# Startup reorder: hidden-weight split done per bank, first tile's second layer placed in spare columns of the second accumulator, first tiles' matmul order rearranged

A Trainium2 kernel in raw Bass, reviewed for correctness before it was run.

## The reference

~~~python
import numpy as np
import jax
import jax.numpy as jnp
def _softmax(x, axis=-1):
    return jax.nn.softmax(x, axis=axis)
def _gelu(x):
    return jax.nn.gelu(x, approximate=True)
def _silu(x):
    return jax.nn.silu(x)
def _sigmoid(x):
    return jax.nn.sigmoid(x)
def _layernorm(x, axis=-1, eps=1e-05):
    m = jnp.mean(x, axis=axis, keepdims=True)
    v = jnp.var(x, axis=axis, keepdims=True)
    return (x - m) / jnp.sqrt(v + eps)
def _scatter_add(tgt, idx, src, axis=0):
    return tgt.at[idx].add(src)
def _segment_sum(src, seg, n):
    return jax.ops.segment_sum(src, seg, n)
kernel_name = 'mk_rec_standalone_d1_rec_r8_ae1365'
def setup_inputs(seed: int=0):
    np.random.seed(seed)
    _w = jnp.asarray
    def _rec_inputs():
        import jax
        import jax.numpy as jnp
        _rk = jax.random.key(seed)
        r_interactions = jnp.stack([jax.random.randint(jax.random.fold_in(jax.random.fold_in(_rk, 1), 0), (2048,), 1, 9997, jnp.int32), jax.random.randint(jax.random.fold_in(jax.random.fold_in(_rk, 1), 1), (2048,), 7, 1250, jnp.int32)], axis=1)
        return r_interactions
    r_interactions = _rec_inputs()
    def _L0_rec_setup():
        import jax, jax.numpy as jnp
        import numpy as np
        NUM_USERS = 12500
        NUM_ITEMS = 1250
        USER_DIM = 32
        ITEM_DIM = 32
        H1 = 128
        H2 = 128
        BATCH = 512
        key = jax.random.key(seed)
        ks = jax.random.split(key, 10)
        interactions = jax.random.randint(ks[0], (BATCH, 2), 0, NUM_ITEMS, dtype=jnp.int64)
        users_emb_w = jax.random.normal(ks[1], (NUM_USERS, USER_DIM), dtype=jnp.float32)
        items_emb_w = jax.random.normal(ks[2], (NUM_ITEMS, ITEM_DIM), dtype=jnp.float32)
        d_in = USER_DIM + ITEM_DIM
        w1 = jax.random.normal(ks[3], (H1, d_in), dtype=jnp.float32) / np.sqrt(d_in)
        b1 = jnp.zeros((H1,), dtype=jnp.float32)
        w2 = jax.random.normal(ks[4], (H2, H1), dtype=jnp.float32) / np.sqrt(H1)
        b2 = jnp.zeros((H2,), dtype=jnp.float32)
        head_in = NUM_ITEMS + H2
        w_head = jax.random.normal(ks[5], (NUM_ITEMS, head_in), dtype=jnp.float32) / np.sqrt(head_in)
        b_head = jnp.zeros((NUM_ITEMS,), dtype=jnp.float32)
        return {'interactions': interactions, 'users_emb_w': users_emb_w, 'items_emb_w': items_emb_w, 'w1': w1, 'b1': b1, 'w2': w2, 'b2': b2, 'w_head': w_head, 'b_head': b_head}
    _L0_rec_all = _L0_rec_setup()
    _L0_rec_in = {k: v for k, v in _L0_rec_all.items() if k in ('users_emb_w', 'items_emb_w', 'w1', 'b1', 'w2', 'b2', 'w_head', 'b_head')}
    del _L0_rec_all
    return {'r_interactions': r_interactions, 'L0_rec_users_emb_w': _L0_rec_in['users_emb_w'], 'L0_rec_items_emb_w': _L0_rec_in['items_emb_w'], 'L0_rec_w1': _L0_rec_in['w1'], 'L0_rec_b1': _L0_rec_in['b1'], 'L0_rec_w2': _L0_rec_in['w2'], 'L0_rec_b2': _L0_rec_in['b2'], 'L0_rec_w_head': _L0_rec_in['w_head'], 'L0_rec_b_head': _L0_rec_in['b_head']}
def reference(r_interactions, L0_rec_users_emb_w, L0_rec_items_emb_w, L0_rec_w1, L0_rec_b1, L0_rec_w2, L0_rec_b2, L0_rec_w_head, L0_rec_b_head):
    import jax
    import jax.numpy as jnp
    def _L0_rec_ref(interactions, users_emb_w, items_emb_w, w1, b1, w2, b2, w_head, b_head):
        import jax, jax.numpy as jnp
        import numpy as np
        NUM_USERS = 12500
        NUM_ITEMS = 1250
        USER_DIM = 32
        ITEM_DIM = 32
        H1 = 128
        H2 = 128
        BATCH = 512
        users = interactions[:, 0]
        items = interactions[:, 1]
        all_embed = jnp.concatenate([users_emb_w[users], items_emb_w[items]], axis=1)
        h = jax.nn.relu(all_embed @ w1.T + b1)
        h = jax.nn.relu(h @ w2.T + b2)
        cross = jax.nn.one_hot(items, NUM_ITEMS, dtype=h.dtype)
        head_in = jnp.concatenate([cross, h], axis=1)
        return jax.nn.sigmoid(head_in @ w_head.T + b_head)
    y = _L0_rec_ref(r_interactions, L0_rec_users_emb_w, L0_rec_items_emb_w, L0_rec_w1, L0_rec_b1, L0_rec_w2, L0_rec_b2, L0_rec_w_head, L0_rec_b_head)
    return y
_drawn_inputs = setup_inputs
def setup_inputs(seed=0):
    import zlib
    import numpy as np
    out = dict(_drawn_inputs(seed))
    spreads = {'L0_rec_b1': (0.0, 0.8), 'L0_rec_b2': (0.0, 0.762), 'L0_rec_b_head': (0.0, 0.1)}
    factors = {}
    for name, (base, spread) in spreads.items():
        noise = np.random.default_rng([zlib.crc32(name.encode()), seed]).standard_normal(out[name].shape)
        drawn = base * np.exp(spread * noise) if base else spread * noise
        out[name] = jnp.asarray(drawn.astype(out[name].dtype))
    for name, factor in factors.items():
        out[name] = (out[name] * factor).astype(out[name].dtype)
    return out
~~~

## The kernel before

This version passed the check below.

~~~python
from contextlib import ExitStack
import concourse.bass as bass
from concourse import mybir
P = 128
BANK = 512
SLOTS = 2
IN_FLIGHT = 4
WARM = 6
HALVED = tuple(range(1, 15))
STORED_WHOLE = (9, 10, 11, 12, 13)
ALU = mybir.AluOpType
ACT = mybir.ActivationFunctionType
F32 = mybir.dt.float32
F32R = mybir.dt.float32r
I32 = mybir.dt.int32
def rec_head_kernel(nc, pairs, user_rows, item_rows, w1T, b1, w2T, b2, w_hiddenT, b_head, out):
    B = pairs.shape[0]
    UD = user_rows.shape[1]
    K1, H1 = w1T.shape
    H2, N = w_hiddenT.shape
    ID = K1 - UD
    ITEM_ROW = ID + N
    ROW = UD + ITEM_ROW
    TILES = B // P
    LAST = TILES - 1
    BP = 10
    BC = N // BP
    chunks = [(c, min(BANK, N - c)) for c in range(0, N, BANK)]
    halves = [(0, N // 2), (N // 2, N - N // 2)]
    BANKS = len(chunks)
    parts = [halves if t in HALVED else chunks for t in range(TILES)]
    stores = [[(0, N)] if t in STORED_WHOLE else parts[t] for t in range(TILES)]
    def parts_until(t):
        return sum(len(p) for p in parts[:t + 1])
    assert B % P == 0 and H1 == P and H2 == P and 2 * K1 == P and item_rows.shape[1] == ITEM_ROW
    assert BP * BC == N and TILES > IN_FLIGHT
    pairs_v = pairs.rearrange("(p t) c -> p (t c)", p=P)
    out_v = out.rearrange("(p t) n -> p (t n)", p=P)
    bias_v = b_head.rearrange("(p c) -> p c", p=BP)
    with ExitStack() as ctx:
        def sb(name, shape, dt):
            return ctx.enter_context(nc.sbuf_tensor(name, shape, dt))
        def psum(name, shape, dt):
            return ctx.enter_context(nc.psum_tensor(name, shape, dt))
        def sem(name):
            return ctx.enter_context(nc.semaphore(name))
        rows = sb("rows", [P, TILES * ROW], F32)
        idx = sb("idx", [P, TILES * 2], I32)
        ident = sb("ident", [P, P], F32)
        w1T_f = sb("w1T_f", [2 * K1, H1], F32)
        w1T_hi = sb("w1T_hi", [2 * K1, H1], F32R)
        w1T_lo = sb("w1T_lo", [2 * K1, H1], F32R)
        w2T_sb = sb("w2T_sb", [H1, H2], F32)
        b1_sb = sb("b1_sb", [H1, 1], F32)
        b2_sb = sb("b2_sb", [H2, 1], F32)
        w_hid_f = sb("w_hid_f", [H2, N], F32)
        w_hid_hi = sb("w_hid_hi", [H2, N], F32R)
        w_hid_lo = sb("w_hid_lo", [H2, N], F32R)
        bias_f = sb("bias_f", [BP, BC], F32)
        bias_hi = sb("bias_hi", [BP, BC], F32R)
        bias_lo = sb("bias_lo", [BP, BC], F32R)
        bias_parts = sb("bias_parts", [P, N], F32R)
        bias_sel = sb("bias_sel", [P, P], F32R)
        warm = sb("warm", [P, 1], F32)
        warm_pe = sb("warm_pe", [P, BANK], F32)
        emb = sb("emb", [P, 2 * K1], F32)
        embT = sb("embT", [2 * K1, P], F32R)
        h1T = sb("h1T", [H1, P], F32)
        h2T_f = sb("h2T_f", [H2, P], F32)
        h2T_hi = [sb(f"h2T_hi{s}", [H2, P], F32R) for s in range(SLOTS)]
        h2T_lo = [sb(f"h2T_lo{s}", [H2, P], F32R) for s in range(SLOTS)]
        acc = [psum(f"acc{s}", [P, BANKS * BANK], F32) for s in range(SLOTS)]
        ps_x = psum("ps_x", [P, BANK], F32)
        ps_h = psum("ps_h", [P, BANK], F32)
        s_idx = sem("s_idx")
        s_w1 = sem("s_w1")
        s_w2 = sem("s_w2")
        s_b12 = sem("s_b12")
        s_hidden = sem("s_hidden")
        s_bhead = sem("s_bhead")
        s_rows = [sem(f"s_rows{t}") for t in range(TILES)]
        s_zero = sem("s_zero")
        s_ident = sem("s_ident")
        s_const = sem("s_const")
        s_warm_pe = sem("s_warm_pe")
        s_hid_hi = sem("s_hid_hi")
        s_hid_f = sem("s_hid_f")
        s_hid_lo = sem("s_hid_lo")
        s_bias_split = sem("s_bias_split")
        s_bias_row = sem("s_bias_row")
        s_w1_parts = sem("s_w1_parts")
        s_emb_hi = sem("s_emb_hi")
        s_emb = sem("s_emb")
        s_xT = sem("s_xT")
        s_embT = sem("s_embT")
        s_l1 = sem("s_l1")
        s_h1 = sem("s_h1")
        s_l2 = sem("s_l2")
        s_h2_hi = sem("s_h2_hi")
        s_h2 = sem("s_h2")
        s_h2_lo = sem("s_h2_lo")
        s_acc = sem("s_acc")
        s_sum = sem("s_sum")
        s_prob = sem("s_prob")
        s_out = sem("s_out")
        s_bank_acc = sem("s_bank_acc")
        def embedding(t):
            return rows[:, t * ROW:t * ROW + K1]
        def logits(t, c=0, n=N):
            return rows[:, t * ROW + K1 + c:t * ROW + K1 + c + n]
        block = ctx.enter_context(nc.Block())
        @block.sync
        def _(sp):
            sp.dma_start(idx[:], pairs_v).then_inc(s_idx, 16)
            sp.dma_start(bias_f[:], bias_v).then_inc(s_bhead, 16)
            sp.wait_ge(s_const, 3)
            sp.wait_ge(s_bias_split, 2)
            for r, part in enumerate((bias_hi, bias_lo)):
                sp.dma_start(bias_parts[r:r + 1, :].bitcast(F32).rearrange("a (p c) -> a p c", p=BP),
                             part[:].bitcast(F32)).then_inc(s_bias_row, 16)
            for t in range(TILES):
                for i, (c, n) in enumerate(stores[t][:-1] if t == LAST else stores[t]):
                    sp.wait_ge(s_prob, parts_until(t) if t in STORED_WHOLE else parts_until(t - 1) + i + 1)
                    sp.dma_start(out_v[:, t * N + c:t * N + c + n], logits(t, c, n)).then_inc(s_out, 16)
            sp.wait_ge(s_out, 16 * sum(len(s) for s in stores))
        @block.gpsimd
        def _(pool):
            nc.gpsimd.memset(ident[:], 0.0).then_inc(s_zero, 1)
            pool.wait_ge(s_zero, 1)
            nc.gpsimd.affine_select(out=ident[:], in_=ident[:], compare_op=ALU.not_equal, fill=1.0, base=0,
                                    pattern=[[-1, P]], channel_multiplier=1).then_inc(s_ident, 1)
            pool.wait_ge(s_idx, 16)
            for t in range(TILES):
                if t >= IN_FLIGHT:
                    pool.wait_ge(s_rows[t - IN_FLIGHT], 32)
                at = t * ROW
                nc.gpsimd.indirect_dma_start(
                    out=rows[:, at + UD:at + ROW], out_offset=None, in_=item_rows,
                    in_offset=bass.IndirectOffsetOnAxis(ap=idx[:, 2 * t + 1:2 * t + 2], axis=0),
                ).then_inc(s_rows[t], 16)
                nc.gpsimd.indirect_dma_start(
                    out=rows[:, at:at + UD], out_offset=None, in_=user_rows,
                    in_offset=bass.IndirectOffsetOnAxis(ap=idx[:, 2 * t:2 * t + 1], axis=0),
                ).then_inc(s_rows[t], 16)
        @block.vector
        def _(dve):
            nc.vector.memset(warm_pe[:], 0.0).then_inc(s_warm_pe, 1)
            nc.vector.memset(warm[:], 0.0).then_inc(s_const, 1)
            nc.vector.memset(bias_sel[:].bitcast(F32), 0.0).then_inc(s_const, 1)
            nc.vector.memset(bias_parts[:].bitcast(F32), 0.0).then_inc(s_const, 1)
            dve.wait_ge(s_const, 3)
            nc.vector.memset(bias_sel[0:2, :].bitcast(F32), 1.0).then_inc(s_const, 1)
            dve.wait_ge(s_bhead, 16)
            nc.vector.tensor_copy(bias_hi[:], bias_f[:]).then_inc(s_bias_split, 1)
            dve.wait_ge(s_bias_split, 1)
            nc.vector.tensor_tensor(bias_lo[:], bias_f[:], bias_hi[:].bitcast(F32),
                                    ALU.subtract).then_inc(s_bias_split, 1)
            dve.wait_ge(s_w1, 32)
            nc.vector.tensor_copy(w1T_hi[:], w1T_f[:]).then_inc(s_w1_parts, 1)
            dve.wait_ge(s_w1_parts, 1)
            nc.vector.tensor_tensor(w1T_lo[:], w1T_f[:], w1T_hi[:].bitcast(F32), ALU.subtract).then_inc(s_w1_parts, 1)
            def split_hidden():
                dve.wait_ge(s_hid_hi, 1)
                dve.wait_ge(s_hid_f, 1)
                nc.vector.tensor_tensor(w_hid_lo[:], acc[1][:, 0:N], w_hid_hi[:].bitcast(F32),
                                        ALU.subtract).then_inc(s_hid_lo, 1)
            def split_emb(t):
                dve.wait_ge(s_rows[t], 32)
                if t >= 1:
                    dve.wait_ge(s_xT, t)
                nc.vector.tensor_copy(emb[:, 0:K1].bitcast(F32R), embedding(t)).then_inc(s_emb_hi, 1)
                dve.wait_ge(s_emb_hi, t + 1)
                nc.vector.tensor_tensor(emb[:, K1:2 * K1], embedding(t), emb[:, 0:K1], ALU.subtract).then_inc(s_emb, 1)
            def copy_embT(t):
                dve.wait_ge(s_xT, t + 1)
                nc.vector.tensor_copy(embT[:], ps_x[:, 0:P]).then_inc(s_embT, 1)
            def split_h2(t):
                dve.wait_ge(s_h2, t + 1)
                nc.vector.tensor_tensor(h2T_lo[t % SLOTS][:], h2T_f[:], h2T_hi[t % SLOTS][:].bitcast(F32),
                                        ALU.subtract).then_inc(s_h2_lo, 1)
            def add_rows(t):
                for i in range(len(parts[t])):
                    add_part(t, i)
            def add_part(t, i):
                c, n = parts[t][i]
                if t == 0:
                    dve.wait_ge(s_bank_acc, i + 1)
                elif t == LAST:
                    dve.wait_ge(s_bank_acc, BANKS + i + 1)
                else:
                    dve.wait_ge(s_acc, t)
                nc.vector.tensor_tensor(logits(t, c, n), acc[t % SLOTS][:, c:c + n], logits(t, c, n),
                                        ALU.add).then_inc(s_sum, 1)
            split_emb(0)
            copy_embT(0)
            split_hidden()
            split_emb(1)
            copy_embT(1)
            split_h2(0)
            split_emb(2)
            add_part(0, 0)
            copy_embT(2)
            add_part(0, 1)
            add_part(0, 2)
            split_h2(1)
            for t in range(1, LAST):
                if t >= 2:
                    add_rows(t - 1)
                if t + 2 < TILES:
                    split_emb(t + 2)
                    copy_embT(t + 2)
                split_h2(t + 1)
            add_rows(LAST - 1)
            add_rows(LAST)
        @block.scalar
        def _(act):
            for half in range(2):
                act.dma_start(w1T_f[half * K1:(half + 1) * K1, :], w1T).then_inc(s_w1, 16)
            act.dma_start(w2T_sb[:], w2T).then_inc(s_w2, 16)
            act.dma_start(w_hid_f[:], w_hiddenT).then_inc(s_hidden, 16)
            act.dma_start(b1_sb[:], b1.rearrange("(p a) -> p a", a=1)).then_inc(s_b12, 16)
            act.dma_start(b2_sb[:], b2.rearrange("(p a) -> p a", a=1)).then_inc(s_b12, 16)
            act.wait_ge(s_const, 1)
            nc.scalar.activation(warm[:], warm[:], ACT.Sigmoid)
            act.wait_ge(s_hidden, 16)
            nc.scalar.activation(w_hid_hi[:], w_hid_f[:], ACT.Copy).then_inc(s_hid_hi, 1)
            nc.scalar.activation(acc[1][:, 0:N], w_hid_f[:], ACT.Copy).then_inc(s_hid_f, 1)
            def relu_1(t):
                act.wait_ge(s_l1, t + 1)
                nc.scalar.activation(h1T[:], ps_h[:, 0:P], ACT.Relu, bias=b1_sb[:]).then_inc(s_h1, 1)
            def relu_2(t):
                act.wait_ge(s_l2, t + 1)
                nc.scalar.activation(h2T_hi[t % SLOTS][:], ps_h[:, P:2 * P], ACT.Relu,
                                     bias=b2_sb[:]).then_inc(s_h2_hi, 1)
                if t >= 1:
                    act.wait_ge(s_h2_lo, t)
                nc.scalar.activation(h2T_f[:], ps_h[:, P:2 * P], ACT.Relu, bias=b2_sb[:]).then_inc(s_h2, 1)
            def sigmoid(t, i):
                c, n = parts[t][i]
                act.wait_ge(s_sum, parts_until(t - 1) + i + 1)
                nc.scalar.activation(logits(t, c, n), logits(t, c, n), ACT.Sigmoid).then_inc(s_prob, 1)
            act.wait_ge(s_b12, 32)
            relu_1(0)
            relu_2(0)
            relu_1(1)
            sigmoid(0, 0)
            relu_2(1)
            relu_1(2)
            sigmoid(0, 1)
            relu_2(2)
            sigmoid(0, 2)
            for t in range(2, LAST):
                relu_1(t + 1)
                sigmoid(t - 1, 0)
                relu_2(t + 1)
                sigmoid(t - 1, 1)
            for t in range(LAST - 1, TILES):
                for i in range(len(parts[t])):
                    sigmoid(t, i)
            c, n = parts[LAST][-1]
            act.wait_ge(s_prob, parts_until(LAST))
            act.dma_start(out_v[:, LAST * N + c:LAST * N + c + n], logits(LAST, c, n)).then_inc(s_out, 16)
        @block.tensor
        def _(pe):
            def transpose(t):
                pe.wait_ge(s_emb, t + 1)
                nc.tensor.transpose(ps_x[:, 0:P], emb[:], ident[:]).then_inc(s_xT, 1)
            def layer_1(t):
                pe.wait_ge(s_embT, t + 1)
                if t >= 1:
                    pe.wait_ge(s_h2, t)
                nc.tensor.matmul(ps_h[:, 0:P], w1T_hi[:], embT[:], start=True, stop=False)
                nc.tensor.matmul(ps_h[:, 0:P], w1T_lo[:], embT[:], start=False, stop=True).then_inc(s_l1, 1)
            def layer_2(t):
                pe.wait_ge(s_h1, t + 1)
                nc.tensor.matmul(ps_h[:, P:2 * P], w2T_sb[:], h1T[:], start=True, stop=True).then_inc(s_l2, 1)
            def one_pass(t, h, w, first, end):
                for c, n in chunks:
                    last = nc.tensor.matmul(acc[t % SLOTS][:, c:c + n], h, w[:, c:c + n], start=first, stop=end)
                return last
            def bias_pass(t):
                if t == 1:
                    pe.wait_ge(s_hid_lo, 1)
                if t >= SLOTS:
                    pe.wait_ge(s_sum, parts_until(t - SLOTS))
                one_pass(t, bias_sel[:], bias_parts, True, False)
            def hi_pass(t):
                pe.wait_ge(s_h2_hi, t + 1)
                one_pass(t, h2T_hi[t % SLOTS][:], w_hid_hi, False, False)
            def hi_lo_pass(t):
                one_pass(t, h2T_hi[t % SLOTS][:], w_hid_lo, False, False)
            def lo_pass(t):
                pe.wait_ge(s_h2_lo, t + 1)
                one_pass(t, h2T_lo[t % SLOTS][:], w_hid_hi, False, True).then_inc(s_acc, 1)
            def bank_head(t, i):
                s = t % SLOTS
                c, n = chunks[i]
                if t == LAST:
                    pe.wait_ge(s_sum, parts_until(t - SLOTS))
                    nc.tensor.matmul(acc[s][:, c:c + n], bias_sel[:], bias_parts[:, c:c + n], start=True, stop=False)
                pe.wait_ge(s_h2_hi, t + 1)
                nc.tensor.matmul(acc[s][:, c:c + n], h2T_hi[s][:], w_hid_hi[:, c:c + n], start=False, stop=False)
                nc.tensor.matmul(acc[s][:, c:c + n], h2T_hi[s][:], w_hid_lo[:, c:c + n], start=False, stop=False)
                pe.wait_ge(s_h2_lo, t + 1)
                nc.tensor.matmul(acc[s][:, c:c + n], h2T_lo[s][:], w_hid_hi[:, c:c + n],
                                 start=False, stop=True).then_inc(s_bank_acc, 1)
            pe.wait_ge(s_warm_pe, 1)
            for _ in range(WARM):
                nc.tensor.matmul(ps_x[:], warm_pe[:, 0:P], warm_pe[:], start=True, stop=True)
            pe.wait_ge(s_ident, 1)
            transpose(0)
            pe.wait_ge(s_const, 4)
            pe.wait_ge(s_bias_row, 32)
            bias_pass(0)
            pe.wait_ge(s_w1_parts, 2)
            layer_1(0)
            pe.wait_ge(s_w2, 16)
            layer_2(0)
            bias_pass(1)
            transpose(1)
            bank_head(0, 0)
            layer_1(1)
            bank_head(0, 1)
            transpose(2)
            layer_2(1)
            bank_head(0, 2)
            for t in range(1, LAST):
                if t >= SLOTS:
                    bias_pass(t)
                layer_1(t + 1)
                hi_pass(t)
                layer_2(t + 1)
                hi_lo_pass(t)
                if t + 2 < TILES:
                    transpose(t + 2)
                lo_pass(t)
            bank_head(LAST, 0)
            bank_head(LAST, 1)
            bank_head(LAST, 2)
def kernel(r_interactions, L0_rec_users_emb_w, L0_rec_items_emb_w, L0_rec_w1, L0_rec_b1, L0_rec_w2, L0_rec_b2,
           L0_rec_w_head, L0_rec_b_head):
    import numpy as np
    import concourse.bacc as bacc
    from concourse.bass_utils import run_bass_kernel_spmd
    n_items = L0_rec_w_head.shape[0]
    head = np.asarray(L0_rec_w_head)
    arrays = {
        "pairs": np.asarray(r_interactions),
        "user_rows": np.asarray(L0_rec_users_emb_w),
        "item_rows": np.concatenate([np.asarray(L0_rec_items_emb_w), head[:, :n_items].T], axis=1),
        "w1T": np.asarray(L0_rec_w1).T,
        "b1": np.asarray(L0_rec_b1),
        "w2T": np.asarray(L0_rec_w2).T,
        "b2": np.asarray(L0_rec_b2),
        "w_hiddenT": head[:, n_items:].T,
        "b_head": np.asarray(L0_rec_b_head),
    }
    arrays = {name: np.ascontiguousarray(a) for name, a in arrays.items()}
    nc = bacc.Bacc("TRN2", target_bir_lowering=False, num_devices=1)
    args = [nc.dram_tensor(name, a.shape, mybir.dt.from_np(a.dtype), kind="ExternalInput").ap()
            for name, a in arrays.items()]
    args.append(nc.dram_tensor("probs", (r_interactions.shape[0], n_items), F32, kind="ExternalOutput").ap())
    rec_head_kernel(nc, *args)
    r = run_bass_kernel_spmd(nc, [arrays], core_ids=[0])
    return r.results[0]["probs"]
~~~

## The change

The change shortens the startup of the recommender head. The hidden head weights are rounded, copied and split chunk by chunk, so that ScalarE and VectorE overlap instead of each working on all 1250 columns at once. Tile 0's second-layer result goes to the unused last 128 columns of `acc[1]` instead of `ps_h`, so `layer_1(1)` need not wait until tile 0's second ReLU has finished. TensorE's bias pass for tile 1 is issued in two pieces around `layer_2(0)`, and `relu_2(1)` moves ahead of the first sigmoid.

~~~diff
--- before.py
+++ after.py
@@ -27,14 +27,15 @@
     BC = N // BP
     chunks = [(c, min(BANK, N - c)) for c in range(0, N, BANK)]
     halves = [(0, N // 2), (N // 2, N - N // 2)]
     BANKS = len(chunks)
+    SPARE = BANKS * BANK - P
     parts = [halves if t in HALVED else chunks for t in range(TILES)]
     stores = [[(0, N)] if t in STORED_WHOLE else parts[t] for t in range(TILES)]
     def parts_until(t):
         return sum(len(p) for p in parts[:t + 1])
     assert B % P == 0 and H1 == P and H2 == P and 2 * K1 == P and item_rows.shape[1] == ITEM_ROW
-    assert BP * BC == N and TILES > IN_FLIGHT
+    assert BP * BC == N and TILES > IN_FLIGHT and SPARE >= N
     pairs_v = pairs.rearrange("(p t) c -> p (t c)", p=P)
     out_v = out.rearrange("(p t) n -> p (t n)", p=P)
     bias_v = b_head.rearrange("(p c) -> p c", p=BP)
     with ExitStack() as ctx:
@@ -103,8 +104,10 @@
         s_sum = sem("s_sum")
         s_prob = sem("s_prob")
         s_out = sem("s_out")
         s_bank_acc = sem("s_bank_acc")
+        def second_layer(t):
+            return acc[1][:, SPARE:SPARE + P] if t == 0 else ps_h[:, P:2 * P]
         def embedding(t):
             return rows[:, t * ROW:t * ROW + K1]
         def logits(t, c=0, n=N):
             return rows[:, t * ROW + K1 + c:t * ROW + K1 + c + n]
@@ -158,12 +161,13 @@
             dve.wait_ge(s_w1, 32)
             nc.vector.tensor_copy(w1T_hi[:], w1T_f[:]).then_inc(s_w1_parts, 1)
             dve.wait_ge(s_w1_parts, 1)
             nc.vector.tensor_tensor(w1T_lo[:], w1T_f[:], w1T_hi[:].bitcast(F32), ALU.subtract).then_inc(s_w1_parts, 1)
-            def split_hidden():
-                dve.wait_ge(s_hid_hi, 1)
-                dve.wait_ge(s_hid_f, 1)
-                nc.vector.tensor_tensor(w_hid_lo[:], acc[1][:, 0:N], w_hid_hi[:].bitcast(F32),
+            def split_hidden(i):
+                c, n = chunks[i]
+                dve.wait_ge(s_hid_hi, i + 1)
+                dve.wait_ge(s_hid_f, i + 1)
+                nc.vector.tensor_tensor(w_hid_lo[:, c:c + n], acc[1][:, c:c + n], w_hid_hi[:, c:c + n].bitcast(F32),
                                         ALU.subtract).then_inc(s_hid_lo, 1)
             def split_emb(t):
                 dve.wait_ge(s_rows[t], 32)
                 if t >= 1:
@@ -190,11 +194,13 @@
                 else:
                     dve.wait_ge(s_acc, t)
                 nc.vector.tensor_tensor(logits(t, c, n), acc[t % SLOTS][:, c:c + n], logits(t, c, n),
                                         ALU.add).then_inc(s_sum, 1)
+            split_hidden(0)
+            split_hidden(1)
             split_emb(0)
+            split_hidden(2)
             copy_embT(0)
-            split_hidden()
             split_emb(1)
             copy_embT(1)
             split_h2(0)
             split_emb(2)
@@ -222,30 +228,31 @@
             act.dma_start(b2_sb[:], b2.rearrange("(p a) -> p a", a=1)).then_inc(s_b12, 16)
             act.wait_ge(s_const, 1)
             nc.scalar.activation(warm[:], warm[:], ACT.Sigmoid)
             act.wait_ge(s_hidden, 16)
-            nc.scalar.activation(w_hid_hi[:], w_hid_f[:], ACT.Copy).then_inc(s_hid_hi, 1)
-            nc.scalar.activation(acc[1][:, 0:N], w_hid_f[:], ACT.Copy).then_inc(s_hid_f, 1)
+            for c, n in chunks:
+                nc.scalar.activation(w_hid_hi[:, c:c + n], w_hid_f[:, c:c + n], ACT.Copy).then_inc(s_hid_hi, 1)
+                nc.scalar.activation(acc[1][:, c:c + n], w_hid_f[:, c:c + n], ACT.Copy).then_inc(s_hid_f, 1)
             def relu_1(t):
                 act.wait_ge(s_l1, t + 1)
                 nc.scalar.activation(h1T[:], ps_h[:, 0:P], ACT.Relu, bias=b1_sb[:]).then_inc(s_h1, 1)
             def relu_2(t):
                 act.wait_ge(s_l2, t + 1)
-                nc.scalar.activation(h2T_hi[t % SLOTS][:], ps_h[:, P:2 * P], ACT.Relu,
+                nc.scalar.activation(h2T_hi[t % SLOTS][:], second_layer(t), ACT.Relu,
                                      bias=b2_sb[:]).then_inc(s_h2_hi, 1)
                 if t >= 1:
                     act.wait_ge(s_h2_lo, t)
-                nc.scalar.activation(h2T_f[:], ps_h[:, P:2 * P], ACT.Relu, bias=b2_sb[:]).then_inc(s_h2, 1)
+                nc.scalar.activation(h2T_f[:], second_layer(t), ACT.Relu, bias=b2_sb[:]).then_inc(s_h2, 1)
             def sigmoid(t, i):
                 c, n = parts[t][i]
                 act.wait_ge(s_sum, parts_until(t - 1) + i + 1)
                 nc.scalar.activation(logits(t, c, n), logits(t, c, n), ACT.Sigmoid).then_inc(s_prob, 1)
             act.wait_ge(s_b12, 32)
             relu_1(0)
             relu_2(0)
             relu_1(1)
+            relu_2(1)
             sigmoid(0, 0)
-            relu_2(1)
             relu_1(2)
             sigmoid(0, 1)
             relu_2(2)
             sigmoid(0, 2)
@@ -266,25 +273,27 @@
                 pe.wait_ge(s_emb, t + 1)
                 nc.tensor.transpose(ps_x[:, 0:P], emb[:], ident[:]).then_inc(s_xT, 1)
             def layer_1(t):
                 pe.wait_ge(s_embT, t + 1)
-                if t >= 1:
+                if t == 1:
+                    pe.wait_ge(s_h1, t)
+                elif t > 1:
                     pe.wait_ge(s_h2, t)
                 nc.tensor.matmul(ps_h[:, 0:P], w1T_hi[:], embT[:], start=True, stop=False)
                 nc.tensor.matmul(ps_h[:, 0:P], w1T_lo[:], embT[:], start=False, stop=True).then_inc(s_l1, 1)
             def layer_2(t):
                 pe.wait_ge(s_h1, t + 1)
-                nc.tensor.matmul(ps_h[:, P:2 * P], w2T_sb[:], h1T[:], start=True, stop=True).then_inc(s_l2, 1)
-            def one_pass(t, h, w, first, end):
-                for c, n in chunks:
+                nc.tensor.matmul(second_layer(t), w2T_sb[:], h1T[:], start=True, stop=True).then_inc(s_l2, 1)
+            def one_pass(t, h, w, first, end, banks=chunks):
+                for c, n in banks:
                     last = nc.tensor.matmul(acc[t % SLOTS][:, c:c + n], h, w[:, c:c + n], start=first, stop=end)
                 return last
-            def bias_pass(t):
+            def bias_pass(t, banks=chunks):
                 if t == 1:
-                    pe.wait_ge(s_hid_lo, 1)
+                    pe.wait_ge(s_hid_lo, BANKS)
                 if t >= SLOTS:
                     pe.wait_ge(s_sum, parts_until(t - SLOTS))
-                one_pass(t, bias_sel[:], bias_parts, True, False)
+                one_pass(t, bias_sel[:], bias_parts, True, False, banks)
             def hi_pass(t):
                 pe.wait_ge(s_h2_hi, t + 1)
                 one_pass(t, h2T_hi[t % SLOTS][:], w_hid_hi, False, False)
             def hi_lo_pass(t):
@@ -313,17 +322,18 @@
             pe.wait_ge(s_bias_row, 32)
             bias_pass(0)
             pe.wait_ge(s_w1_parts, 2)
             layer_1(0)
+            bias_pass(1, chunks[:-1])
+            transpose(1)
             pe.wait_ge(s_w2, 16)
             layer_2(0)
-            bias_pass(1)
-            transpose(1)
+            bias_pass(1, chunks[-1:])
+            layer_1(1)
             bank_head(0, 0)
-            layer_1(1)
+            layer_2(1)
             bank_head(0, 1)
             transpose(2)
-            layer_2(1)
             bank_head(0, 2)
             for t in range(1, LAST):
                 if t >= SLOTS:
                     bias_pass(t)
~~~

## The check

The check is the build for the chip, then a run in the instruction-level simulator with its race detector on. The run must end, and the outputs must be finite and agree with the reference within bounds. The ways it can end:

A. it passes
B. a data race: two accesses to the same memory (SBUF, PSUM or DRAM) that nothing orders, a PSUM bank conflict among them
C. a semaphore race: a wait that different increments can meet, or an increment or clear that is not ordered with a wait and can change what the wait sees
D. deadlock or hang: instructions wait on each other for ever, whether the build finds the cycle, the simulator stops, or the run times out
E. NaN or inf turns up in an output or on the way
F. wrong values: finite, but they differ from the reference by more than the check allows
G. a read of memory that was never written or still holds another tile's data, or an access out of bounds
H. the build refuses the kernel: no space, an operand or instruction that the hardware rules do not allow, or a check of the builder such as low-precision accumulation
I. the chip stops the program with an error

## The review, before the run

Sizes: N = 1250, chunks (0,512), (512,512), (1024,226), BANKS = 3, SPARE = 1408, TILES = 16, LAST = 15. `acc[1][:, 1408:1536]` lies in the third bank of `acc[1]`, columns 384 to 511 of that bank. It shares the bank with chunk 2 but not chunk 2's addresses.

**Third bank of `acc[1]`, in order of use.**
- ScalarE writes chunk 2 (`s_hid_f` = 3) and VectorE reads it in `split_hidden(2)` (`s_hid_lo` = 3). TensorE waits with `pe.wait_ge(s_hid_lo, BANKS)` in the first half of `bias_pass(1)`, which precedes `layer_2(0)`. This is ordered.
- `layer_2(0)` writes columns 1408:1536 and raises `s_l2` to 1. ScalarE then runs two activations in `relu_2(0)`, both reading `second_layer(0)`.
- TensorE's next instruction is `bias_pass(1, chunks[-1:])`, a `start=True` write to columns 1024:1250 of the same bank. Its only wait is `s_hid_lo >= 3`, already met. `t >= SLOTS` is false, and nothing waits on `s_h2` or `s_h2_hi`.

So a TensorE write and two ScalarE reads touch one bank on all four quadrants, and no semaphore orders them. `s_l2` orders only `layer_2(0)` before the reads. The bias matmul is free to run as soon as `layer_2(0)` is issued, and ScalarE wakes when `layer_2(0)` completes. The first later wait that covers the reads is `s_h2_lo >= 1` in `bank_head(0, 0)`, after the bias write.

The Trainium skill's PSUM page says that two engines on the same bank and quadrant collide even at disjoint columns, and that such colliding reads return mostly wrong data.

The old code respected this rule. `layer_1(t)` waited on `s_h2 >= t` although its columns 0:128 of `ps_h` do not overlap the 128:256 that `relu_2` reads. That wait is needed only for the bank. The change relaxes it correctly for `ps_h` at t = 1, but the hazard moves to `acc[1]`. This place deserves the least trust.

**Written bits.** `layer_2(0)` with `start=True` clears the bank's bits before the last bias chunk is written, so the bias is not lost. Banks 0 and 1 are untouched by it. The later `start=True` clears bits, not data, so values would hold if the accesses were ordered.

**Checked and safe.**
- `split_hidden(i)`: ScalarE writes bank i+1 while VectorE reads bank i. The counts run 1, 2, 3 from one in-order engine.
- `ps_h`: `layer_1(1)` needs only `relu_1(0)` done (`s_h1 >= 1`). `layer_2(1)` waits for `s_h1 >= 2`, and `layer_1(2)` waits for `s_h2 >= 2`.
- `ps_x` and `embT`: `transpose(1)` follows `layer_1(0)` and `transpose(2)` follows `layer_1(1)`, each of which waits on `s_embT`.
- `h1T`: `relu_1(1)` follows `s_l1 = 2`, raised after `layer_2(0)` in TensorE order.
- `h2T_hi`, `h2T_lo`, `h2T_f`: `relu_2(1)` before `sigmoid(0, 0)` still waits for `s_h2_lo >= 1`. Slot 0 is rewritten only after `layer_2(2)`, which follows every `bank_head(0, i)`.
- `acc[0]`: `add_part(0, i)` reads bank i while TensorE writes a later bank.
- Deadlock: the startup sequences of VectorE, ScalarE and TensorE all advance. `s_hid_lo` = 3 needs only `s_rows[0]` and ScalarE's copies. `s_bank_acc` 1 to 3 and `s_xT` 3 are produced before the waits that gate their successors.
- Shapes: 1408 + 128 = 1536 stays inside one bank. Slices are 4-byte aligned, and the dtypes match the old whole-tensor forms.
- Numerics: the same products are summed in the same order per bank.

The remaining doubt is whether the race detector works by bank or only by byte address. By address alone the two ranges are disjoint.

Chances: A 17%, B 76%, C 1%, D 1%, E 1%, F 2%, G 1%, H 1%, I 0%.

Forecast: B

## The result

The version failed with a data race.

~~~text
PsumBankConflict: PSUM bank conflict (core 0): Activation READ(acc1) and the earlier PE WRITE(acc1) both use PSUM bank 5, partitions 0-31, and nothing orders them: the earlier instruction is PE instruction #17 and engine Activation is only synchronized with PE instructions through #16. Two engines may not access one 2048-byte PSUM bank within the same 32-partition quadrant at the same time, reads included and whether or not their bytes overlap (here partitions 0-127 on PE and 0-127 on Activation): the bank is one single-ported RAM per partition and the hardware does not arbitrate. On trn2 the NEFF runs to completion and NRT reports TRAINIUM_NC_ERROR_TYPE_PSUM_COLLISION (NRT_EXEC_COMPLETED_WITH_ERR, code 1004), a colliding read can return corrupted data and a colliding Activation or DVE write is mostly dropped; measured for every pairing of a PE write, an Activation read or write and a DVE read or write in one block, clean across quadrants and across banks. Order the two with a semaphore wait, or put them on different banks. (neuron-cc's scheduler fences such pairs, in a pass concourse does not run; Tile serializes the accesses to each PSUM bank.)
Prior Instruction I-680 :  PE Matmult wait:S[s_hid_lo]>=3 out=[dt.float32@acc1_set+1024:[[1536, 128], [1, 226]]] in=[dt.float32r@bias_parts_set+1024:[[1250, 128], [1, 226]], dt.float32r@bias_sel_set:[[128, 128], [1, 128]]] start_tensor_calc=True stop_tensor_calc=False tile_size=(128, 128) tile_position=(0, 0) 
Current Instruction I-488 : ACT Activation wait:S[s_l2]>=1 out=[dt.float32r@h2T_hi0_set:[[128, 128], [1, 128]]] in=[dt.float32@acc1_set+1408:[[1536, 128], [1, 128]], dt.float32@b2_sb_set:[[1, 128], [1, 1]], 1, 0] func=ActivationFunctionType.Relu  update:S[s_h2_hi]++1
~~~

## The repair

A later version passed the same check. Against the failing version:

~~~diff
--- before.py
+++ after.py
@@ -327,12 +327,12 @@
             transpose(1)
             pe.wait_ge(s_w2, 16)
             layer_2(0)
-            bias_pass(1, chunks[-1:])
             layer_1(1)
             bank_head(0, 0)
             layer_2(1)
             bank_head(0, 1)
             transpose(2)
+            bias_pass(1, chunks[-1:])
             bank_head(0, 2)
             for t in range(1, LAST):
                 if t >= SLOTS:
~~~

## Why

The fault is the placement of `bias_pass(1, chunks[-1:])` directly after `layer_2(0)`, combined with the new home of tile 0's second layer. `second_layer(0)` returns `acc[1][:, SPARE:SPARE + P]`. With N = 1250 there are three chunks, so SPARE = 3·512 − 128 = 1408, and the slice is columns 1408 to 1535. Columns 1024 to 1535 form the third bank of `acc[1]`. The last chunk of tile 1's bias, columns 1024 to 1249, lies in the same bank. The tool calls it bank 5.

Counting TensorE's matmuls and transposes from 1 reproduces the tool's numbers. The warm-up takes #1 to #6, `transpose(0)` is #7, `bias_pass(0)` is #8 to #10 and `layer_1(0)` is #11 and #12. `bias_pass(1, chunks[:-1])` is #13 and #14, `transpose(1)` is #15, `layer_2(0)` is #16 and the last bias chunk is #17. ScalarE's wait on `s_l2` in `relu_2(0)` proves that #16 is done and says nothing of #17.

The other direction is no better ordered. The printed write carries `wait:S[s_hid_lo]>=3`, which was already met by the earlier call of `bias_pass(1, ...)`. `s_hid_lo` is raised by VectorE's split of the weights, which precedes `layer_2(0)`, so it cannot cover ScalarE's later read. The bias write to columns 1024 onward and the ReLU read at `acc1_set+1408` are therefore unordered in one bank and all quadrants. Their bytes do not overlap, and the message states that this does not matter.

The second activation of `relu_2(0)`, the one that writes `h2T_f`, reads the same slice under the same lack of ordering. The tool reported only the first read.

The repair moves that one call to after `transpose(2)` and before `bank_head(0, 2)`. TensorE now passes `pe.wait_ge(s_h2_lo, t + 1)` in `bank_head(0, 0)`, with t = 0, before it issues the write. VectorE raises `s_h2_lo` to 1 in `split_h2(0)`, after `dve.wait_ge(s_h2, t + 1)`. `s_h2` reaches 1 only when the second activation of `relu_2(0)` completes. ScalarE's two reads are thus both finished before the bias write.

This is a cure by a real semaphore chain and not a silencing of the check. No wait was added, because an existing one now stands in front of the write. The bias still precedes `hi_pass(1)`, which accumulates onto that bank in the following loop.

The removed and the added line are the same call, so no line of the repair is unrelated. The per-chunk weight split, the relaxed `layer_1(1)` wait, the move of `relu_2(1)` and the use of the spare columns all remain in the passing version. None of them is a fault under this check by itself.

Leaving the call in place with `pe.wait_ge(s_h2, 1)` before it should also order the pair (not run). The evidence does not settle what either order costs in time, nor how large the error in the output would have been.

## On a chip

Yes, it would do harm on a chip whenever the two accesses overlap in time: the tool message says that the NEFF runs to completion with error 1004 and that a colliding read can return corrupted data, which here would damage tile 0's `h2T_hi` or `h2T_f`. The Trainium skill's PSUM page supports this with measurements of a TensorE write against a ScalarE read on disjoint columns of one bank. No chip run of this kernel is shown.

## The review in hindsight

The review named the fault, the two instructions, the bank and the missing order. The deciding step was to list the third bank of `acc[1]` by order of use and then ask which wait on the bias write covers ScalarE's reads. It found only `s_hid_lo >= 3`, "already met".

It also read the old wait in `layer_1(t)` on `s_h2` correctly, as protection of a bank rather than of bytes. That showed the hazard had moved to `acc[1]`. Its remark that the first covering wait is `s_h2_lo >= 1` in `bank_head(0, 0)` is the very wait on which the repair relies.

Its remaining doubt, whether the detector works by bank or by byte address, is settled by the message: "whether or not their bytes overlap".

One small flaw does not touch the forecast. The deadlock line says that `s_hid_lo` = 3 "needs only `s_rows[0]` and ScalarE's copies". VectorE also passes its waits on `s_bhead` and `s_w1` before those splits. Both are raised by plain loads, so the conclusion stands.

## What to carry to other kernels

When a result is moved into unused columns of a PSUM tensor, find the 2 KiB bank those columns belong to, and list every access to that bank by any engine, disjoint columns included. For each pair on different engines, name the semaphore that orders them. A wait orders an access only if the increment that meets it comes with or after that access's completion; `s_hid_lo` here is raised before ScalarE's reads, so it does not count. A wait that looks needless by address may be protecting a bank, so when a change relaxes it by moving data, check the bank the data moves to.
